# A change to a kernel

A Trainium2 kernel in raw Bass for eight cores. Each change is traced through the code before it is run; then its result is given, and at the end why.

## The inputs

From the reference program:

~~~python
kernel_name = 'mk_flamingo_gated_d2_seqx_r8_ea9c28'
~~~

The reference program's inputs, by name, type and shape, before any split over the cores:

~~~text
x: float32 [4, 256, 256]
ctx_1024: float32 [4, 256, 128]
g_xattn: float32 [2]
g_ffn: float32 [2]
L0_xattn_in_proj_w: float32 [256, 128]
L0_xattn_conv_w: float32 [256, 4]
L0_xattn_conv_b: float32 [256]
L0_xattn_x_proj_w: float32 [40, 256]
L0_xattn_dt_proj_w: float32 [256, 8]
L0_xattn_dt_proj_b: float32 [256]
L0_xattn_A_log: float32 [256, 16]
L0_xattn_D: float32 [256]
L0_ffn_gate_w: float32 [14, 256]
L0_ffn_cls_w: float32 [14, 256]
L0_ffn_extra_scale: float32 [14]
L0_ffn_extra_bias: float32 [14]
L0_ffn_wg: float32 [14, 176, 256]
L0_ffn_wu: float32 [14, 176, 256]
L0_ffn_wd: float32 [14, 256, 176]
L0_ffn_sg: float32 [352, 256]
L0_ffn_su: float32 [352, 256]
L0_ffn_sd: float32 [256, 352]
L1_xattn_in_proj_w: float32 [256, 128]
L1_xattn_conv_w: float32 [256, 1, 4]
L1_xattn_conv_b: float32 [256]
L1_xattn_x_proj_w: float32 [40, 256]
L1_xattn_dt_proj_w: float32 [256, 8]
L1_xattn_dt_proj_b: float32 [256]
L1_xattn_A_log: float32 [256, 16]
L1_xattn_D: float32 [256]
L1_ffn_router_w: float32 [16, 256]
L1_ffn_router_bias: float32 [16]
L1_ffn_Wu: float32 [16, 256, 128]
L1_ffn_Wg: float32 [16, 256, 128]
L1_ffn_Wd: float32 [16, 128, 256]
L1_ffn_Su: float32 [1, 256, 256]
L1_ffn_Sg: float32 [1, 256, 256]
L1_ffn_Sd: float32 [1, 256, 256]
~~~

## The kernel

This version passes the check below. Parts that the changes do not touch are left out, as marked.

~~~python
from contextlib import ExitStack
import concourse.bass as bass
from concourse import mybir
import numpy as np
F32 = mybir.dt.float32
BF16 = mybir.dt.bfloat16
F32R = mybir.dt.float32r
U32 = mybir.dt.uint32
ALU = mybir.AluOpType
ACT = mybir.ActivationFunctionType
AX_X = mybir.AxisListType.X
P = 128
CORES = 8
NB = 4
L = 256
D = 256
DCTX = 128
NH = D // P
OWN = L // NH
NS = 16
DR = 8
TAPS = 4
PAD = TAPS - 1
NQ = NS // 2
UNITS = 2 * NQ
GRP = 32
EXPERTS = (14, 16)
INTER = (176, 128)
SHARED = (352, 256)
PIECE = 256
HIDDEN = tuple(EXPERTS[y] * INTER[y] + SHARED[y] for y in range(2))
NP = tuple(HIDDEN[y] // PIECE for y in range(2))
WIDE = NH * 2 * PIECE
EPS = 1e-5
GU_BANKS = 3
STATES = 5
Z_NORM, X_NORM, NORMS = (0, 4), (2, 6), 7
HALF_NORMS = (Z_NORM[1], Z_NORM[1] + 1)
RW = (2 * EXPERTS[0], EXPERTS[1])
TOKENS = (NH, 1)
FFN = [(0, j, t) for j in range(NP[0] - 2) for t in range(NH)]
FFN += [(0, j, t) for t in range(NH) for j in range(NP[0] - 2, NP[0])]
FFN += [(1, j, 0) for j in range(NP[1])]
FIRST = (0, NP[0] * NH)
def columns(parts):
    out, at = {}, 0
    for name, n in parts:
        out[name] = (at, at + n)
        at += n
    return out, at
CONV, CONVCOLS = columns((("w_in", D), ("conv", NH * (TAPS + 1))))
PK, PKCOLS = columns((("D", NH), ("A_log", NH * NS), ("xp", NH * P), ("w_dt", D)))
CONST, CONSTCOLS = columns((("ident", P), ("iota", NS), ("router0", NH * RW[0]), ("router1", NH * RW[1])))
ROW, ROWCOLS = columns((("gates", 4), ("keep", NH), ("scale0", EXPERTS[0]), ("bias0", EXPERTS[0]),
                        ("bias1", EXPERTS[1])))
LAST_UNIT = NQ - 1
HIDDEN_LAG, TURN_LAG, DOWN_LAG = (0, 1), (2, 3), (3, 4)
HIDDEN_AT = {0: (0,), 1: (), 2: (), 3: (1,), 4: (2,), 5: (3, 4)}
GATE_UNIT = 2
LATE_AT = {0: "dt", 2: "dt_exp", 4: "z_norm"}
TURNED_AT = ({20: (18, 19), 21: (20,), 22: (21,)}, {})
DOWN_AT = ({21: (18, 19), 22: (20, 21)}, {11: (7, 8)})
HIDS = 3
EARLY_PLACES = 6
DOWN_SPLITS = [(1, j) for j in range(NP[1])]
SPLIT_LAG, EARLY_DOWNS, DOWN_SLOTS = 2, 4, (7, 11, 15, 20)
SCAN_STEP = 3
DOWN_PLACES = 6
def splits_before(i):
    return sum(1 for y, j, _ in FFN[:i] if (y, j) in DOWN_SPLITS)
def segments(y, j):
    out, f = [], j * PIECE
    while f < (j + 1) * PIECE:
        if f < SHARED[y]:
            e, end = EXPERTS[y], SHARED[y]
        else:
            e = (f - SHARED[y]) // INTER[y]
            end = SHARED[y] + (e + 1) * INTER[y]
        end = min(end, (j + 1) * PIECE)
        out.append((f - j * PIECE, end - j * PIECE, e))
        f = end
    return out
def order():
    o = []
    o.extend([("brep", 0), ("brep", 1), ("crep", 0), ("decay", 0), ("prep", 1), ("bmul", 0)])
    for g in range(NQ):
        o.append(("ccopy", g))
        if g + 1 < NQ:
            o.extend([("decay", g + 1), ("bmul", g + 1)])
        if g in LATE_AT and LATE_AT[g] != "dt":
            o.append((LATE_AT[g], 1))
        o.append(("scan", g))
        if g == GATE_UNIT:
            o.append(("factors", 0))
        if g + 2 < NQ:
            o.append(("brep", g + 2))
        if LATE_AT.get(g) == "dt":
            o.append(("dt", 1))
        o.append(("cmul", g))
        if g + 1 < NQ:
            o.append(("crep", g + 1))
        if g >= 1:
            o.append(("sum", g - 1))
    o.extend([("late", 0), ("sum", NQ - 1)])
    o.extend([("gate", 0), ("rest", 1), ("turn_y", 0), ("renorm", 0), ("turn_x", 0), ("x_parts", 0)])
    o.append(("skip", 1))
    slots, reps, creps = {}, {}, {}
    for p in range(NQ):
        k = SCAN_STEP + 2 * p
        reps[k] = [("brep", NQ + p)]
        creps[k + 1] = [("crep", NQ + p), ("ccopy", NQ + p)]
        for h in range(NH):
            slots.setdefault(k + h, []).extend([("half_decay", (NQ + p, h)), ("half_scan", (NQ + p, h))])
        slots.setdefault(k + 2, []).append(("cmul", NQ + p))
    for j in range(NP[1]):
        slots.setdefault(TOKENS[0] * j + SPLIT_LAG, []).extend([("hi", (1, j)), ("lo", (1, j))])
    for j in range(EARLY_DOWNS):
        slots.setdefault(DOWN_SLOTS[j], []).extend([("down_hi", (1, j)), ("down_lo", (1, j))])
    def ffn(y):
        n = NP[y] * TOKENS[y]
        def turn(steps):
            for m in steps:
                if 0 <= m < n:
                    o.extend([("turn_hid", FIRST[y] + m), ("hid_out", FIRST[y] + m)])
        def low(steps):
            o.extend([("hid_low", FIRST[y] + m) for m in steps if 0 <= m < n and FFN[FIRST[y] + m][:2] in DOWN_SPLITS])
        for k in range(max(DOWN_AT[y]) + 1):
            i = FIRST[y] + k
# ... lines 129 to 131 left out
            if k < n:
                if y == 0:
                    o.extend(creps.get(k, []))
                o.append(("gate_up", i))
                if y == 0:
                    o.extend(reps.get(k, []))
            elif y == 0:
                o.append(("x_first", 0))
# ... lines 140 to 181 left out
    return o
def wait(eng, sem, value):
    if value > 0:
        eng.wait_ge(sem, value)
def build(nc, x_in, ctx_in, conv_in, pack_in, wide_in, down_in, row_in, const_in, sel_in, out):
    with ExitStack() as stack:
        def sb(name, shape, dt=F32, on=stack):
            return on.enter_context(nc.sbuf_tensor(name, shape, dt))
        def ps(name, cols=512, on=stack):
            return on.enter_context(nc.psum_tensor(name, [P, cols], F32))
        def sem(name):
            return stack.enter_context(nc.semaphore(name))
# ... lines 194 to 211 left out
            sp_w = sb("sp_w", [P, 2, NH * L], on=softplus)
            sp_ln = sb("sp_ln", [P, 2, NH * L], on=softplus)
            sp_q = sb("sp_q", [P, 2, NH * L], on=softplus)
        assert DOWN_PLACES * 2 * D == 3 * 2 * NH * L
        down_hi = sb("down_hi", [P, DOWN_PLACES, 2 * D], F32R)
        du = sb("du", [P, 2, NH, L])
        skip = sb("skip", [P, 2, NH, L])
        state = sb("state", [P, STATES, NH * 2 * L])
        c_now = sb("c_now", [P, 2, 2 * L])
        acc = sb("acc", [P, NH, 2, OWN])
        acc_sum = sb("acc_sum", [P, NH, OWN])
        stat = sb("stat", [P, NORMS, 6])
        mv = sb("mv", [P, NORMS, 2])
        rstd = sb("rstd", [P, NORMS])
        minus_half = sb("minus_half", [P, 1])
        normed = sb("normed", [P, NH, D])
        z_shift = sb("z_shift", [P, 2, NH])
        z_normed = sb("z_normed", [P, NH, D])
        z_silu = sb("z_silu", [P, NH, L])
# ... lines 231 to 272 left out
        ps_b = ps("ps_b")
# ... lines 274 to 311 left out
        sp_part = sem("sp_part")
        delta_begun = sem("delta_begun")
        delta_ready = sem("delta_ready")
        du_ready = sem("du_ready")
        skip_ready = sem("skip_ready")
        brep_psum = sem("brep_psum")
        crep_psum = sem("crep_psum")
        c_copied = sem("c_copied")
        dbu_done = sem("dbu_done")
        decay_ready = sem("decay_ready")
        scan_done = sem("scan_done")
        weighted_by_pool = sem("weighted_by_pool")
        weighted_by_vector = sem("weighted_by_vector")
        scan_half = sem("scan_half")
        summed = sem("summed")
        acc_done = sem("acc_done")
        acc_pair = sem("acc_pair")
        acc_whole = sem("acc_whole")
        stat_done = sem("stat_done")
# ... lines 331 to 370 left out
        def pk(y, name):
            a, b = PK[name]
            return pack[y][:, a:b]
        def conv_col(y, name):
            a, b = CONV[name]
            return conv_w[y][:, a:b]
        def const_of(name):
            a, b = CONST[name]
            return const[:, a:b]
        def row_of(name):
            a, b = ROW[name]
            return row[:, a:b]
        ident, iota, keep = const_of("ident"), const_of("iota"), row_of("keep")
        router_w = [const_of(f"router{y}").rearrange("p (d n) -> p d n", d=NH) for y in range(2)]
        def flat(a):
            return a.rearrange("p a b -> p (a b)")
        def in_bank(y, h):
            return (ps_gu[0], ps_gu[1], ps_gu[2], ps_b)[2 * y + h]
        def proj_bank(y):
            return (ps_x, ps_out[0])[y]
        def logits_bank(y):
            return (ps_x, ps_out[1])[y]
        def dt_bank(y):
            return (ps_t, ps_out[0])[y]
        def gu_bank(i):
            return ps_gu[i % GU_BANKS] if i < FIRST[1] else (*ps_gu, ps_b)[(i - FIRST[1]) % (GU_BANKS + 1)]
        def gu_before(i):
            return i - GU_BANKS if i < FIRST[1] + GU_BANKS else i - GU_BANKS - 1
        def b_bank(g):
            return (ps_b, ps_x)[g % 2] if g < NQ else ps_b
        def c_bank(g):
            return ps_out[1][:, 0:2 * L] if g < NQ else ps_t[:, 2 * OWN:4 * OWN]
        def halves_done(g, h):
            return NQ + NH * (g - NQ) + h
        def turn_bank(t):
            return (ps_x, ps_t)[t]
        def turned(t):
            return turn_bank(t)[:, 0:D].rearrange("p (d n) -> p d n", d=NH)
        def hid_bank(i):
            return ps_x if FFN[i][:2] in DOWN_SPLITS and i % 2 else ps_t
        def hid_before(i):
            return next((m for m in reversed(range(i)) if hid_bank(m) is hid_bank(i)), None)
        def pool_weighted(g):
            return g + 1 if g < LAST_UNIT - 1 else g + 2
        def wait_weighted(eng, g):
            eng.wait_ge(weighted_by_pool, pool_weighted(g))
            if g == LAST_UNIT:
                eng.wait_ge(weighted_by_vector, 1)
        def state_read(g):
            return (summed, g + 1) if g < NQ else (acc_done, g - NQ + 1)
        def halve_conv(eng, ops, y):
            eng.wait_ge(conv_s[y], 16)
            ops.tensor_scalar(flat(conv_half[:, y]), conv_col(y, "conv"), 0.5, None, ALU.mult).then_inc(conv_halved[y], 1)
        def softplus_rest(eng, ops, y):
            eng.wait_ge(sp_round, y + 1)
            ops.tensor_tensor(sp_q[:, y], sp_w[:, y], sp_q[:, y], ALU.subtract).then_inc(sp_rest, 1)
        def less_high(eng, ops, y):
            eng.wait_ge(b_high, y + 1)
            eng.wait_ge(proj_copied, y + 1)
            ops.tensor_tensor(rest[2 * GRP:, y], rest[2 * GRP:, y], bstack[2 * GRP:, y], ALU.subtract).then_inc(b_rest, 1)
        def less_mid(eng, ops, y):
            eng.wait_ge(b_mid, y + 1)
            ops.tensor_tensor(bstack[3 * GRP:, y], rest[3 * GRP:, y], bstack[3 * GRP:, y],
                              ALU.subtract).then_inc(b_split, 1)
        def softplus_parts(y):
            return [slice(h * L, (h + 1) * L) for h in range(NH)] if y == 0 else [slice(0, NH * L)]
        def unit(g):
            return state[:, g % STATES].rearrange("p (h i l) -> p h i l", h=NH, i=2)
        def cmul(eng, ops, g, halves):
            c = c_now[:, g % 2].rearrange("p (i l) -> p i l", i=2).unsqueeze(1)
            eng.wait_ge(c_copied, g + 1)
            if g == LAST_UNIT:
                eng.wait_ge(scan_half, 1)
            else:
                eng.wait_ge(scan_done, g + 1)
            states = unit(g)[:, halves]
            return ops.tensor_tensor(states, states, c.broadcast_to([P, halves.stop - halves.start, 2, L]), ALU.mult)
# ... lines 448 to 450 left out
        def _(sp):
            def load(to, src, signal):
                sp.dma_start(to, src).then_inc(signal, 16)
            def raw(y, j):
                load(wide_raw[:, j, 1 - y], wide_in[y][j], raw_s[y][j])
            def down(y, j):
                load(down_w[:, j], down_in[y][j], down_s[j])
# ... lines 458 to 486 left out
            sp.wait_ge(stored, 16)
        @block.gpsimd
        def _(pool):
            nc.gpsimd.memset(idle[:], 0.0).then_inc(idle_set, 1)
            nc.gpsimd.memset(xdt[:], 1.0)
            nc.gpsimd.memset(ones[:], 1.0)
            nc.gpsimd.memset(minus_half[:], -0.5)
            for y in range(2):
                ins = nc.gpsimd.memset(cw[y][:, :, EXPERTS[y]:EXPERTS[y] + 1], 0.5)
            ins.then_inc(const_set, 1)
            def lo(j):
                pool.wait_ge(wide_hi_done, j + 1)
                nc.gpsimd.tensor_tensor(wide_hl[:, j, 0], wide_raw[:, j, 0], wide_hl[:, j, 1].bitcast(F32),
                                        ALU.subtract).then_inc(wide_lo_done, 1)
            def low_down(y, j):
                n = DOWN_SPLITS.index((y, j))
                pool.wait_ge(down_hi_done, n + 1)
                nc.gpsimd.tensor_tensor(down_lo[:, j], down_w[:, j], down_hi[:, n % DOWN_PLACES].bitcast(F32),
                                        ALU.subtract).then_inc(down_lo_done, 1)
            def weigh_u(y):
                pool.wait_ge(pack_s[y], 16)
                pool.wait_ge(u_ready, NH * (y + 1))
                for h in range(NH):
                    ins = nc.gpsimd.tensor_scalar(skip[:, y, h], u[:, y, h], pk(y, "D")[:, h:h + 1], None, ALU.mult)
                ins.then_inc(skip_ready, 1)
            def inverse_std(n):
                pool.wait_ge(eps_done, n + 1)
                nc.gpsimd.tensor_tensor(rstd[:, n:n + 1], rstd[:, n:n + 1], minus_half[:], ALU.pow).then_inc(rstd_done, 1)
            pool.wait_ge(const_set, 1)
            halve_conv(pool, nc.gpsimd, 1)
            less_high(pool, nc.gpsimd, 0)
            less_mid(pool, nc.gpsimd, 0)
            pool.wait_ge(du_ready, 1)
            pool.wait_ge(b_split, 1)
            weigh_u(0)
            for t in range(NH):
                inverse_std(Z_NORM[0] + t)
            def cmul_own(g):
                own = unit(g)[:, :, :, OWN:L]
                c = c_now[:, g % 2, 0:2 * OWN].rearrange("p (i l) -> p i l", i=2)
                pool.wait_ge(c_copied, g + 1)
                pool.wait_ge(scan_done, halves_done(g + 1, 0))
                ins = nc.gpsimd.tensor_tensor(acc[:] if g == NQ else own, own,
                                              c.unsqueeze(1).broadcast_to([P, NH, 2, OWN]), ALU.mult)
                ins.then_inc(weighted_by_pool, 1)
                wait_weighted(pool, g)
                if g == NQ:
                    pool.sem_inc(acc_done, 1)
                else:
                    pool.wait_ge(acc_done, g - NQ)
                    nc.gpsimd.tensor_tensor(acc[:], acc[:], own, ALU.add).then_inc(acc_done, 1)
            for what, arg in steps:
                if what == "cmul":
                    if arg < NQ:
                        whole = slice(0, NH)
                        parts = {LAST_UNIT - 1: (slice(0, 1), slice(1, NH)), LAST_UNIT: (slice(0, 1),)}.get(arg, (whole,))
                        for part in parts:
                            cmul(pool, nc.gpsimd, arg, part).then_inc(weighted_by_pool, 1)
                    else:
                        cmul_own(arg)
                elif what == "rest":
                    softplus_rest(pool, nc.gpsimd, arg)
                elif what == "skip":
                    weigh_u(arg)
# ... lines 551 to 554 left out
                elif what == "renorm":
                    for t in range(TOKENS[arg]):
                        inverse_std(X_NORM[arg] + t)
                elif what == "z_own":
                    for t in range(NH):
                        inverse_std(Z_NORM[1] + t)
        @block.scalar
        def _(act):
            def copy(to, src):
                return nc.scalar.activation(to, src, ACT.Identity)
            def hi(j):
                act.wait_ge(raw_s[1][j], 16)
                act.wait_ge(gu_psum, NH * (j + 1))
                copy(wide_hl[:, j, 1], wide_raw[:, j, 0]).then_inc(wide_hi_done, 1)
            def high_down(y, j):
                act.wait_ge(down_s[j], 16 * (y + 1))
                n = DOWN_SPLITS.index((y, j))
                if n < DOWN_PLACES:
                    act.wait_ge(du_ready, 2)
                else:
                    before = DOWN_SPLITS[n - DOWN_PLACES]
                    act.wait_ge(down_done, max(i for i, step in enumerate(FFN) if step[:2] == before) + 1)
                copy(down_hi[:, n % DOWN_PLACES], down_w[:, j]).then_inc(down_hi_done, 1)
            def first_tap(y):
                act.wait_ge(conv_halved[y], 1)
                for h in range(NH):
                    act.wait_ge(proj_psum, NH * y + h + 1)
                    nc.scalar.activation(xc[:, y, h], in_bank(y, h)[:, PAD:PAD + L], ACT.Identity,
                                         bias=conv_half[:, y, h, TAPS:TAPS + 1],
                                         scale=conv_half[:, y, h, PAD:PAD + 1]).then_inc(tap_begun, 1)
            def conv_out(y):
                for h in range(NH):
                    act.wait_ge(tap_done[h], PAD * (y + 1))
                    nc.scalar.activation(v_th[:, y, h * L:(h + 1) * L], xc[:, y, h], ACT.Tanh).then_inc(conv_tanh, 1)
            def proj_out(y):
                act.wait_ge(xdbl_psum, y + 1)
                act.wait_ge(const_set, 1)
                copy(xdt[0:DR, y], proj_bank(y)[0:DR, 0:L]).then_inc(xdt_ready, 1)
                copy(bstack[:, y], proj_bank(y)[:, 0:L]).then_inc(b_high, 1)
                copy(rest[2 * GRP:, y], proj_bank(y)[2 * GRP:, 0:L]).then_inc(proj_copied, 1)
            def dt_in(y):
                act.wait_ge(dt_psum, y + 1)
                nc.scalar.activation(sp_w[:, y], dt_bank(y)[:], ACT.Abs).then_inc(dt_abs, 1)
            def dt_exp_of(y):
                act.wait_ge(dt_abs, y + 1)
                nc.scalar.activation(sp_w[:, y], sp_w[:, y], ACT.Exp, scale=-1.0).then_inc(dt_exp, 1)
            def dt_log(y):
                act.wait_ge(dt_exp, y + 1)
                for part in softplus_parts(y):
                    nc.scalar.activation(sp_ln[:, y, part], sp_w[:, y, part], ACT.Ln,
                                         bias=ones[:, 0:1]).then_inc(dt_ln, 1)
# ... lines 606 to 608 left out
            def a_out(y):
                act.wait_ge(pack_s[y], 16)
                nc.scalar.activation(a_neg[:, y], pk(y, "A_log"), ACT.Exp).then_inc(a_exp, 1)
# ... lines 612 to 622 left out
            def half_decays(g, h):
                act.wait_ge(delta_ready, 2)
                act.wait_ge(a_ready, 2)
                act.wait_ge(edge_set, 3)
                act.wait_ge(scan_done, halves_done(g, h))
                for i in range(2):
                    n = h * NS + 2 * (g - NQ) + i
                    ins = nc.scalar.activation(ps_x[:, i * L + 1:(i + 1) * L], delta[:, 1, h, 1:L], ACT.Exp,
                                               scale=a_neg[:, 1, n:n + 1])
                ins.then_inc(decay_ready, 1)
            def decays(g):
                act.wait_ge(delta_ready, 1)
                act.wait_ge(a_ready, 1)
                if g == 0:
                    act.wait_ge(edge_set, 2)
                wait(act, scan_done, g - 1)
                for h in range(NH):
                    for i in range(2):
                        o, n = (h * 2 + i) * L, h * NS + 2 * g + i
                        ins = nc.scalar.activation(ps_decay[g % 2][:, o + 1:o + L], delta[:, 0, h, 1:L], ACT.Exp,
                                                   scale=a_neg[:, 0, n:n + 1])
                ins.then_inc(decay_ready, 1)
            for what, arg in steps:
                if what == "ccopy":
                    cols = 2 * L if arg < NQ else 2 * OWN
                    act.wait_ge(crep_psum, arg + 1)
                    if arg >= 2:
                        wait_weighted(act, arg - 2)
                    copy(c_now[:, arg % 2, 0:cols], c_bank(arg)).then_inc(c_copied, 1)
                elif what == "decay":
                    decays(arg)
                elif what == "half_decay":
                    half_decays(*arg)
                elif what == "hi":
                    hi(arg[1])
                elif what == "down_hi":
                    high_down(*arg)
                elif what == "prep":
                    a_out(1)
                    proj_out(1)
# ... lines 663 to 668 left out
                elif what == "dt":
                    dt_in(1)
                    copy(sp_w[:, 0], dt_bank(1)[:]).then_inc(dt_taken, 1)
                elif what == "dt_exp":
                    dt_exp_of(1)
# ... lines 674 to 694 left out
                elif what == "x_parts":
                    if arg:
                        act.wait_ge(xn_psum, NH + 1)
                        copy(xn_hi[:, :, 0:OWN], turned(0)).then_inc(xn_hi_ready, 1)
                        act.wait_ge(xn_lo_ready, 1)
                    for t in range(TOKENS[arg]):
                        act.wait_ge(xn_psum, NH * arg + t + 1)
                        copy(xn_next[:, :, t * P:(t + 1) * P], turned(t)).then_inc(xn_next_ready, 1)
                elif what == "scores":
                    if arg == 0:
# ... lines 705 to 712 left out
                elif what == "tanh":
                    act.wait_ge(gu_psum, arg + 1)
                    wait(act, hid_done, arg + 1 - HIDS)
                    nc.scalar.activation(th[:, arg % HIDS], gu_bank(arg)[:, 0:PIECE], ACT.Tanh,
                                         scale=0.5).then_inc(tanh_done, 1)
                elif what == "hid_out":
                    act.wait_ge(hid_psum, arg + 1)
                    wait(act, down_done, arg - 1)
                    to = hid_hi if FFN[arg][:2] in DOWN_SPLITS else hid_t
                    copy(flat(to[:, arg % 2]), hid_bank(arg)[:, 0:2 * P]).then_inc(hid_t_ready, 1)
        @block.tensor
        def _(pe):
            def in_proj(y):
                pe.wait_ge(conv_s[y], 16)
                pe.wait_ge(ctx_s[y], 16)
                for h in range(NH):
                    pe.matmul(in_bank(y, h)[:, 0:L + PAD], conv_col(y, "w_in")[:, h * P:(h + 1) * P], ctx_t[:, y],
                              start=True, stop=True).then_inc(proj_psum, 1)
            def proj(y):
                pe.wait_ge(pack_s[y], 16)
                for h in range(NH):
                    pe.wait_ge(u_ready, NH * y + h + 1)
                    mm = pe.matmul(proj_bank(y)[:, 0:L], pk(y, "xp")[:, h * P:(h + 1) * P], u[:, y, h],
                                   start=(h == 0), stop=(h == 1))
                mm.then_inc(xdbl_psum, 1)
            def dt(y):
                pe.wait_ge(xdt_ready, y + 1)
                if y:
                    pe.wait_ge(proj_copied, 2)
                for h in range(NH):
                    mm = pe.matmul(dt_bank(y)[:, h * L:(h + 1) * L], pk(y, "w_dt")[0:DR + 1, h * P:(h + 1) * P],
                                   xdt[0:DR + 1, y], start=True, stop=True)
                mm.then_inc(dt_psum, 1)
            def keep_warm(bank, n):
                for _ in range(n):
                    pe.matmul(bank[:], idle[:, 0:P], idle[:], start=True, stop=True)
# ... lines 749 to 756 left out
            def rep(bank, g, first, part, done):
                n = part.stop - part.start
                for i in range(2):
                    col = first + 2 * (g % NQ) + i
                    mm = pe.matmul(bank[:, i * n:(i + 1) * n], sel[:, col:col + 1].broadcast_to([P, P]),
                                   bstack[:, g // NQ, part], start=True, stop=True)
                mm.then_inc(done, 1)
            def add_up(g):
# ... lines 765 to 769 left out
                if g >= LAST_UNIT - 1:
                    for h in (range(NH) if g < LAST_UNIT else reversed(range(NH))):
                        if g == LAST_UNIT and h:
                            pe.wait_ge(weighted_by_vector, 1)
                        else:
                            pe.wait_ge(weighted_by_pool, pool_weighted(g) - (1 if g < LAST_UNIT and h == 0 else 0))
                        for i in range(2):
                            mm = pe.matmul(ps_out[0][:, h * L:(h + 1) * L], ident, unit(g)[:, h, i], start=False,
                                           stop=(g == LAST_UNIT and h == 0 and i == 1))
                else:
                    wait_weighted(pe, g)
                    for i in range(2):
                        mm = pe.matmul(ps_out[0][:], ident, unit(g)[:, :, i], start=False, stop=False)
                mm.then_inc(summed, 1)
            copies = [0]
            def turn(bank, tiles, done):
                for n, tile in enumerate(tiles):
                    mm = pe.transpose(bank[:, n * P:(n + 1) * P], tile, ident)
                mm.then_inc(done, 1)
            for what, arg in steps:
                if what == "brep":
                    pe.wait_ge(b_split, arg // NQ + 1)
                    if arg == 0:
                        pe.wait_ge(sel_s, 16)
                    wait(pe, dbu_done, arg - 1 if arg < NQ else halves_done(arg, 0))
                    rep(b_bank(arg), arg, 0, slice(0, L), brep_psum)
                elif what == "crep":
                    if arg == 0:
                        pe.wait_ge(b_split, 1)
                    else:
                        pe.wait_ge(c_copied, arg)
                    if arg >= NQ:
                        pe.wait_ge(hid_t_ready, SCAN_STEP + 1 + 2 * (arg - NQ) - TURN_LAG[0])
                    rep(c_bank(arg), arg, NS, slice(0, L) if arg < NQ else slice(OWN, L), crep_psum)
                    copies[0] = arg + 1
                elif what == "sum":
                    add_up(arg)
                elif what == "prep":
                    proj(1)
                elif what == "dt":
                    dt(1)
                elif what == "turn_y":
                    if arg:
                        keep_warm(ps_b, 8)
                        pe.wait_ge(mv_done, Z_NORM[1] + NH)
                        keep_warm(ps_b, 6)
                        pe.wait_ge(rstd_done, Z_NORM[1] + NH)
                        keep_warm(ps_b, 2)
                    for t in range(TOKENS[arg]):
# ... lines 819 to 835 left out
                elif what == "gate_up":
                    y, j, t = FFN[arg]
                    toks = slice(t * P, (t + 1) * P)
                    wait(pe, hid_done, gu_before(arg) + 1)
                    if y == 0:
                        if j == 0:
# ... lines 842 to 856 left out
                elif what == "turn_hid":
# ... lines 858 to 861 left out
                    if before is not None:
                        pe.wait_ge(hid_t_ready, before + 1)
                        wait(pe, hid_lo_ready, splits_before(before + 1))
                    for blk in range(2):
                        mm = pe.transpose(hid_bank(arg)[:, blk * P:(blk + 1) * P], hid[:, arg % HIDS, blk * P:(blk + 1) * P], ident)
# ... lines 867 to 887 left out
        def _(dve):
            def conv(y):
                dve.wait_ge(conv_halved[y], 1)
                for n, k in enumerate(reversed(range(PAD))):
                    for h in range(NH):
                        if n == 0:
                            dve.wait_ge(tap_begun, NH * y + h + 1)
                        else:
                            dve.wait_ge(tap_done[h], PAD * y + n)
                        nc.vector.scalar_tensor_tensor(out=xc[:, y, h], in0=in_bank(y, h)[:, k:k + L],
                                                       scalar=conv_half[:, y, h, k:k + 1], in1=xc[:, y, h],
                                                       op0=ALU.mult, op1=ALU.add).then_inc(tap_done[h], 1)
            def silu_conv(y):
                for h in range(NH):
                    dve.wait_ge(conv_tanh, NH * y + h + 1)
                    nc.vector.scalar_tensor_tensor(out=u[:, y, h], in0=v_th[:, y, h * L:(h + 1) * L], scalar=1.0,
                                                   in1=xc[:, y, h], op0=ALU.add, op1=ALU.mult).then_inc(u_ready, 1)
            def split_b(y, part):
                if part == 0:
                    less_high(dve, nc.vector, y)
                elif part == 1:
                    dve.wait_ge(b_rest, y + 1)
                    nc.vector.tensor_copy(bstack[2 * GRP:, y], rest[2 * GRP:, y]).then_inc(b_mid, 1)
                else:
                    less_mid(dve, nc.vector, y)
            def softplus_start(y):
                w, q = sp_w[:, y], sp_q[:, y]
                dve.wait_ge(dt_exp, y + 1)
                nc.vector.tensor_scalar(q, w, 1.0, -1.0, ALU.add, ALU.add).then_inc(sp_round, 1)
                if y == 0:
                    softplus_rest(dve, nc.vector, y)
            def softplus_part(y):
                dve.wait_ge(sp_rest, y + 1)
                raw = sp_w[:, 0] if y else dt_bank(0)[:]
                if y:
                    dve.wait_ge(dt_taken, 1)
                nc.vector.scalar_tensor_tensor(out=sp_q[:, y], in0=raw, scalar=0.0, in1=sp_q[:, y], op0=ALU.max,
                                               op1=ALU.add).then_inc(sp_part, 1)
            def softplus_end(y):
                dve.wait_ge(sp_part, y + 1)
                for n, part in enumerate(softplus_parts(y)):
                    dve.wait_ge(dt_ln, NH * y + n + 1)
                    ins = nc.vector.tensor_tensor(flat(delta[:, y])[:, part], sp_ln[:, y, part], sp_q[:, y, part], ALU.add)
                    ins.then_inc(delta_begun if y == n == 0 else delta_ready, 1)
            def delta_u(y):
                if y == 0:
                    dve.wait_ge(delta_begun, 1)
                    nc.vector.tensor_tensor(du[:, 0, 0], delta[:, 0, 0], u[:, 0, 0], ALU.mult)
                dve.wait_ge(delta_ready, y + 1)
                if y == 0:
                    nc.vector.tensor_tensor(du[:, 0, 1], delta[:, 0, 1], u[:, 0, 1], ALU.mult).then_inc(du_ready, 1)
                    return
                nc.vector.scalar_tensor_tensor(out=du[:, 1, :, 0:OWN], in0=delta[:, 1, :, 0:OWN], scalar=keep[:, 1:2],
                                               in1=u[:, 1, :, 0:OWN], op0=ALU.mult, op1=ALU.mult)
                nc.vector.tensor_tensor(du[:, 1, :, OWN:L], delta[:, 1, :, OWN:L], u[:, 1, :, OWN:L],
                                        ALU.mult).then_inc(du_ready, 1)
            holds = [0]
            def hold():
                nc.vector.memset(pause[:, holds[0]:holds[0] + 1], 0.0)
                holds[0] += 1
            def stats(n, src):
                hold()
                nc.vector.bn_stats(stat[:, n], src).then_inc(stat_done, 1)
            def moments(n, between=None):
                dve.wait_ge(stat_done, n + 1)
                hold()
                nc.vector.bn_aggr(mv[:, n], stat[:, n]).then_inc(mv_done, 1)
                if between:
                    between()
                dve.wait_ge(mv_done, n + 1)
                nc.vector.tensor_scalar(rstd[:, n:n + 1], mv[:, n, 1:2], EPS, 4.0 if n in HALF_NORMS else 1.0, ALU.add,
                                        ALU.mult).then_inc(eps_done, 1)
            def normalise(n, to, src):
                dve.wait_ge(mv_done, n + 1)
                dve.wait_ge(rstd_done, n + 1)
                return nc.vector.tensor_scalar(to, src, mv[:, n, 0:1], rstd[:, n:n + 1], ALU.subtract, ALU.mult)
# ... lines 964 to 972 left out
            def a_negate(y):
                dve.wait_ge(a_exp, y + 1)
                nc.vector.tensor_scalar(a_neg[:, y], a_neg[:, y], -1.0, None, ALU.mult).then_inc(a_ready, 1)
# ... lines 976 to 985 left out
            def shift(y, t):
                n = Z_NORM[y] + t
                dve.wait_ge(rstd_done, n + 1)
                nc.vector.scalar_tensor_tensor(out=z_shift[:, y, t:t + 1], in0=mv[:, n, 0:1], scalar=-1.0,
                                               in1=rstd[:, n:n + 1], op0=ALU.mult, op1=ALU.mult).then_inc(z_shifted, 1)
            def factors():
                for t in range(NH):
                    shift(0, t)
                dve.wait_ge(gate_tanh, 1)
                nc.vector.tensor_scalar(gate_f[:, 0:1], gate_f[:, 0:1], 0.5, None, ALU.mult).then_inc(gate_ready, 1)
            def late():
                dve.wait_ge(z_normed_s, 1)
                dve.wait_ge(z_tanh, 1)
                nc.vector.scalar_tensor_tensor(out=flat(z_silu[:]), in0=flat(z_silu[:]), scalar=1.0,
                                               in1=flat(z_normed[:]), op0=ALU.add, op1=ALU.mult).then_inc(z_silu_done, 1)
                softplus_start(1)
                dve.wait_ge(row_s, 16)
                dve.wait_ge(const_s, 16)
                dve.wait_ge(gate_ready, 1)
# ... lines 1005 to 1019 left out
            def sum_of_pairs():
                dve.wait_ge(acc_done, NQ)
                nc.vector.tensor_tensor(acc_sum[:], acc[:, :, 0], acc[:, :, 1], ALU.add).then_inc(acc_pair, 1)
                dve.wait_ge(acc_pair, 1)
                dve.wait_ge(skip_ready, 2)
                nc.vector.tensor_tensor(acc_sum[:], acc_sum[:], skip[:, 1, :, OWN:L], ALU.add).then_inc(acc_whole, 1)
            def add_ffn(t):
                dve.wait_ge(down_done, FFN.index((0, NP[0] - 1, t)) + 1)
                nc.vector.scalar_tensor_tensor(out=x[:, t], in0=ps_out[t][:, 0:D], scalar=gate_f[:, 2:3], in1=x[:, t],
                                               op0=ALU.mult, op1=ALU.add).then_inc(x_added, 1)
            def z_own():
                def pick(t):
                    dve.wait_ge(z_begun, t + 1)
                    nc.vector.scalar_tensor_tensor(out=z_pick[:, t], in0=x[:, t, OWN:D], scalar=keep[:, 1:2],
                                                   in1=z_pick[:, t], op0=ALU.mult, op1=ALU.add).then_inc(z_picked, 1)
# ... lines 1035 to 1055 left out
            def running(y, t):
                return x[:, t] if y == 0 else x_own[:]
# ... lines 1058 to 1078 left out
            def chain(ins):
                count[0] += 1
                ins.then_inc(router_step, 1)
                dve.wait_ge(router_step, count[0])
            def over(y, a):
                return a.unsqueeze(2).broadcast_to([P, TOKENS[y], EXPERTS[y]])
            def routed(y):
                return lg[:, 0:TOKENS[y], 0:EXPERTS[y]] if y else r_b[:, :, 0:EXPERTS[y]]
            def logits_out(y):
                nt = TOKENS[y]
                dve.wait_ge(logits_psum, y + 1)
                src = logits_bank(y)[:, 0:nt * 32].rearrange("p (t n) -> p t n", t=nt)[:, :, 0:RW[y]]
                nc.vector.tensor_copy(lg[:, 0:nt, 0:RW[y]], src).then_inc(logits_done, 1)
                if y == 0:
                    dve.wait_ge(logits_done, 1)
                    edges = ps_x[:].rearrange("p (i l) -> p i l", i=2)[:, :, 0:1]
                    nc.vector.memset(edges, 0.0).then_inc(edge_set, 1)
# ... lines 1096 to 1109 left out
            def softmax():
                e, total = r_e[:, 0:NH, 0:EXPERTS[0]], r_sum[:, 0:NH]
                dve.wait_ge(router_exp, 1)
                chain(nc.vector.tensor_reduce(total, e, AX_X, ALU.add))
                chain(nc.vector.reciprocal(total, total))
                count[0] += 1
                nc.vector.tensor_tensor(e, e, over(0, total), ALU.mult).then_inc(router_step, 1)
            def rank(y):
                nt, ne = TOKENS[y], EXPERTS[y]
                def wide(a):
                    return a.unsqueeze(1).broadcast_to([P, nt, ne])
# ... lines 1121 to 1135 left out
                for place, to in ((0, mk), (1, a)):
                    ins = nc.vector.tensor_tensor(to, wide(iota[:, 0:ne]),
                                                  top_f[:, 0:nt, place:place + 1].broadcast_to([P, nt, ne]), ALU.is_equal)
                chain(ins)
                chain(nc.vector.tensor_tensor(mk, mk, a, ALU.add))
# ... lines 1141 to 1152 left out
            def hidden(i):
                y, j, t = FFN[i]
                dve.wait_ge(silu_done, i + 1)
                if j:
                    dve.wait_ge(cw_ready, y + 1)
                wait(dve, hid_psum, i + 1 - HIDS)
                for f0, f1, e in segments(y, j):
                    ins = nc.vector.scalar_tensor_tensor(out=hid[:, i % HIDS, f0:f1],
                                                         in0=gu_bank(i)[:, PIECE + f0:PIECE + f1],
                                                         scalar=cw[y][:, t, e:e + 1], in1=th[:, i % HIDS, f0:f1],
                                                         op0=ALU.mult, op1=ALU.mult)
                ins.then_inc(hid_done, 1)
            for what, arg in steps:
                if what == "bmul":
                    dve.wait_ge(du_ready, 1)
                    dve.wait_ge(brep_psum, arg + 1)
                    if arg >= STATES:
                        dve.wait_ge(*state_read(arg - STATES))
                    b = b_bank(arg)[:].rearrange("p (i l) -> p i l", i=2)
                    nc.vector.tensor_tensor(unit(arg), du[:, 0].unsqueeze(2).broadcast_to([P, NH, 2, L]),
                                            b.unsqueeze(1).broadcast_to([P, NH, 2, L]), ALU.mult).then_inc(dbu_done, 1)
                elif what == "scan":
                    dve.wait_ge(dbu_done, arg + 1)
                    dve.wait_ge(decay_ready, arg + 1)
                    s, a = state[:, arg % STATES], ps_decay[arg % 2]
                    if arg == LAST_UNIT:
                        half = NH * L
                        nc.vector.tensor_tensor_scan(s[:, 0:half], a[:, 0:half], s[:, 0:half], 0.0, ALU.mult,
                                                     ALU.add).then_inc(scan_half, 1)
                        nc.vector.tensor_tensor_scan(s[:, half:], a[:, half:], s[:, half:], 0.0, ALU.mult,
                                                     ALU.add).then_inc(scan_done, 1)
                    else:
                        nc.vector.tensor_tensor_scan(s, a[:], s, 0.0, ALU.mult, ALU.add).then_inc(scan_done, 1)
                elif what == "half_scan":
                    g, h = arg
                    dve.wait_ge(du_ready, 2)
                    dve.wait_ge(brep_psum, g + 1)
                    dve.wait_ge(*state_read(g - STATES))
                    b = b_bank(g)[:].rearrange("p (i l) -> p i l", i=2)
                    nc.vector.tensor_tensor(unit(g)[:, h], du[:, 1, h].unsqueeze(1).broadcast_to([P, 2, L]), b,
                                            ALU.mult).then_inc(dbu_done, 1)
                    dve.wait_ge(dbu_done, halves_done(g, h) + 1)
                    dve.wait_ge(decay_ready, halves_done(g, h) + 1)
                    s = state[:, g % STATES, h * 2 * L:(h + 1) * 2 * L]
                    nc.vector.tensor_tensor_scan(s, ps_x[:], s, 0.0, ALU.mult, ALU.add).then_inc(scan_done, 1)
                elif what == "cmul" and arg == LAST_UNIT:
                    dve.wait_ge(c_copied, arg + 1)
                    dve.wait_ge(scan_done, arg + 1)
                    c = c_bank(arg).rearrange("p (i l) -> p i l", i=2)
                    nc.vector.tensor_tensor(unit(arg)[:, 1], unit(arg)[:, 1], c, ALU.mult).then_inc(weighted_by_vector, 1)
                elif what == "factors":
                    factors()
# ... lines 1205 to 1247 left out
                elif what == "add_ffn":
                    dve.wait_ge(down_done, len(FFN))
                    nc.vector.scalar_tensor_tensor(out=x_own[:], in0=ps_out[0][:, 0:D], scalar=gate_f[:, 3:4],
                                                   in1=x_own[:], op0=ALU.mult, op1=ALU.add).then_inc(x_added, 1)
def kernel(**inp):
# ... lines 1253 to 1258 left out
    def halves(a):
        return a.reshape(NH, P, -1).transpose(1, 0, 2)
    def packed(y):
        g = lambda n: v[f"L{y}_xattn_{n}"]
        proj = g("x_proj_w").T
        w_dt = np.concatenate([g("dt_proj_w").T, g("dt_proj_b")[None, :], zeros((P - DR - 1, D), np.float32)], 0)
        parts = [halves(g("D")[:, None]), halves(g("A_log")),
                 halves(np.concatenate([proj[:, :DR], zeros((D, GRP - DR), np.float32)] + [proj[:, DR:]] * 3, 1)),
                 w_dt]
        return np.concatenate([p.reshape(P, -1) for p in parts], 1)
    def conv_weights(y):
        g = lambda n: v[f"L{y}_xattn_{n}"]
        taps = np.concatenate([g("conv_w").reshape(D, TAPS), g("conv_b")[:, None]], 1)
        return np.concatenate([g("in_proj_w").T, halves(taps).reshape(P, -1)], 1)
    def expert_weights(gate, up, down):
        n = gate.shape[1] // PIECE
        w = np.stack([gate, up], 1).reshape(NH, P, 2, n, PIECE).transpose(3, 1, 0, 2, 4).reshape(n, P, -1)
        d = down.reshape(n, 2, P, D).transpose(0, 2, 1, 3).reshape(n, P, -1)
        return w, d
# ... lines 1278 to 1287 left out
    shared = {
        "conv0": conv_weights(0), "conv1": conv_weights(1), "pack0": packed(0), "pack1": packed(1),
        "wide0": wide0, "wide1": wide1, "down0": down0, "down1": down1,
        "const": np.concatenate([np.eye(P, dtype=np.float32), np.tile(np.arange(NS, dtype=np.float32), (P, 1)),
# ... lines 1292 to 1296 left out
    def of_core(core):
        b, half = divmod(core, NH)
        ctx = v["ctx_1024"][b].T
        whole = np.concatenate([zeros((DCTX, PAD), np.float32), ctx], 1)
        window = np.concatenate([zeros((DCTX, OWN + PAD), np.float32), ctx[:, :OWN]], 1) if half == 0 else whole
        own = {"x": v["x"][b].reshape(NH, P, D).transpose(1, 0, 2), "ctx": np.stack([whole, window], 1),
               "row": np.concatenate([v["g_xattn"], v["g_ffn"], np.array([1 - half, half], np.float32),
                                      f("extra_scale"), f("extra_bias"), f1("router_bias")])[None, :]}
        arrays = {**shared, **{n: np.ascontiguousarray(a) for n, a in own.items()}}
        return {n + "_in": a for n, a in arrays.items()}
    per_core = [of_core(c) for c in range(CORES)]
    nc = _bacc.Bacc("TRN2", target_bir_lowering=False, num_devices=CORES)
    aps = {n: nc.dram_tensor(n, a.shape, _mybir.dt.from_np(a.dtype), kind="ExternalInput").ap()
           for n, a in per_core[0].items()}
    out = nc.dram_tensor("out", (P, D), _mybir.dt.float32, kind="ExternalOutput").ap()
# ... lines 1312 to 1317 left out
~~~

## The check

Each version is built for the chip and then run in the instruction-level simulator with its race detector on. The run must end, and the outputs must be finite and agree with the reference within bounds. A version can fail by a data race, a semaphore race, a deadlock, NaN or inf, wrong values, a read of memory that it has not written, or a refusal by the build. The simulator fills memory that was never written with NaN and refuses most reads of bytes that still belong to an earlier tile.

## Change 1, to the kernel above

~~~diff
--- before.py
+++ after.py
@@ -54,6 +54,7 @@
 ROW, ROWCOLS = columns((("gates", 4), ("keep", NH), ("scale0", EXPERTS[0]), ("bias0", EXPERTS[0]),
                         ("bias1", EXPERTS[1])))
 LAST_UNIT = NQ - 1
+POOL_UNITS = (2, 5)
 HIDDEN_LAG, TURN_LAG, DOWN_LAG = (0, 1), (2, 3), (3, 4)
 HIDDEN_AT = {0: (0,), 1: (), 2: (), 3: (1,), 4: (2,), 5: (3, 4)}
 GATE_UNIT = 2
@@ -82,21 +83,31 @@
     return out
 def order():
     o = []
-    o.extend([("brep", 0), ("brep", 1), ("crep", 0), ("decay", 0), ("prep", 1), ("bmul", 0)])
+    o.extend([("brep", 0), ("brep", 1), ("crep", 0), ("decay", 0), ("bmul", 0), ("brep", 2), ("b_copy", 2),
+              ("decay", 1), ("ccopy", 0), ("prep", 1), ("bmul", 1)])
     for g in range(NQ):
-        o.append(("ccopy", g))
-        if g + 1 < NQ:
-            o.extend([("decay", g + 1), ("bmul", g + 1)])
+        if g:
+            o.append(("ccopy", g))
+        if 0 < g < NQ - 1:
+            o.append(("decay", g + 1))
+        if 0 < g < NQ - 1 and g + 1 not in POOL_UNITS:
+            o.append(("bmul", g + 1))
         if g in LATE_AT and LATE_AT[g] != "dt":
             o.append((LATE_AT[g], 1))
+        if g == 2:
+            o.extend([("brep", g + 2), ("brep", g + 3), ("b_copy", g + 3)])
         o.append(("scan", g))
         if g == GATE_UNIT:
             o.append(("factors", 0))
-        if g + 2 < NQ:
+        if g == 1 or 3 < g < NQ - 2:
             o.append(("brep", g + 2))
+        if g == 0:
+            o.append(("bmul", POOL_UNITS[0]))
         if LATE_AT.get(g) == "dt":
             o.append(("dt", 1))
         o.append(("cmul", g))
+        if g == 2:
+            o.append(("bmul", POOL_UNITS[1]))
         if g + 1 < NQ:
             o.append(("crep", g + 1))
         if g >= 1:
@@ -218,6 +229,7 @@
         skip = sb("skip", [P, 2, NH, L])
         state = sb("state", [P, STATES, NH * 2 * L])
         c_now = sb("c_now", [P, 2, 2 * L])
+        b_now = sb("b_now", [P, 2 * L])
         acc = sb("acc", [P, NH, 2, OWN])
         acc_sum = sb("acc_sum", [P, NH, OWN])
         stat = sb("stat", [P, NORMS, 6])
@@ -318,6 +330,8 @@
         crep_psum = sem("crep_psum")
         c_copied = sem("c_copied")
         dbu_done = sem("dbu_done")
+        b_copied = sem("b_copied")
+        dbu_by_pool = sem("dbu_by_pool")
         decay_ready = sem("decay_ready")
         scan_done = sem("scan_done")
         weighted_by_pool = sem("weighted_by_pool")
@@ -402,6 +416,12 @@
             return ps_out[1][:, 0:2 * L] if g < NQ else ps_t[:, 2 * OWN:4 * OWN]
         def halves_done(g, h):
             return NQ + NH * (g - NQ) + h
+        def pool_units(g):
+            return sum(1 for n in POOL_UNITS if n <= g)
+        def units_by_vector(g):
+            return g + 1 - pool_units(g)
+        def half_units_by_vector(g, h):
+            return halves_done(g, h) - len(POOL_UNITS)
         def turn_bank(t):
             return (ps_x, ps_t)[t]
         def turned(t):
@@ -519,8 +539,6 @@
             pool.wait_ge(du_ready, 1)
             pool.wait_ge(b_split, 1)
             weigh_u(0)
-            for t in range(NH):
-                inverse_std(Z_NORM[0] + t)
             def cmul_own(g):
                 own = unit(g)[:, :, :, OWN:L]
                 c = c_now[:, g % 2, 0:2 * OWN].rearrange("p (i l) -> p i l", i=2)
@@ -535,8 +553,21 @@
                 else:
                     pool.wait_ge(acc_done, g - NQ)
                     nc.gpsimd.tensor_tensor(acc[:], acc[:], own, ALU.add).then_inc(acc_done, 1)
+            def bmul(g):
+                b = b_now[:].rearrange("p (i l) -> p i l", i=2)
+                pool.wait_ge(du_ready, 1)
+                pool.wait_ge(b_copied, pool_units(g))
+                if g >= STATES:
+                    pool.wait_ge(*state_read(g - STATES))
+                nc.gpsimd.tensor_tensor(unit(g), du[:, 0].unsqueeze(2).broadcast_to([P, NH, 2, L]),
+                                        b.unsqueeze(1).broadcast_to([P, NH, 2, L]), ALU.mult).then_inc(dbu_by_pool, 1)
             for what, arg in steps:
-                if what == "cmul":
+                if what == "bmul" and arg in POOL_UNITS:
+                    bmul(arg)
+                    if arg == POOL_UNITS[0]:
+                        for t in range(NH):
+                            inverse_std(Z_NORM[0] + t)
+                elif what == "cmul":
                     if arg < NQ:
                         whole = slice(0, NH)
                         parts = {LAST_UNIT - 1: (slice(0, 1), slice(1, NH)), LAST_UNIT: (slice(0, 1),)}.get(arg, (whole,))
@@ -649,6 +680,11 @@
                     if arg >= 2:
                         wait_weighted(act, arg - 2)
                     copy(c_now[:, arg % 2, 0:cols], c_bank(arg)).then_inc(c_copied, 1)
+                elif what == "b_copy":
+                    act.wait_ge(brep_psum, arg + 1)
+                    if arg > POOL_UNITS[0]:
+                        act.wait_ge(dbu_by_pool, pool_units(arg) - 1)
+                    copy(b_now[:], b_bank(arg)[:]).then_inc(b_copied, 1)
                 elif what == "decay":
                     decays(arg)
                 elif what == "half_decay":
@@ -791,7 +827,12 @@
                     pe.wait_ge(b_split, arg // NQ + 1)
                     if arg == 0:
                         pe.wait_ge(sel_s, 16)
-                    wait(pe, dbu_done, arg - 1 if arg < NQ else halves_done(arg, 0))
+                    if arg >= NQ:
+                        pe.wait_ge(dbu_done, half_units_by_vector(arg, 0))
+                    elif arg - 2 in POOL_UNITS:
+                        pe.wait_ge(b_copied, pool_units(arg - 2))
+                    elif arg >= 2:
+                        pe.wait_ge(dbu_done, units_by_vector(arg - 2))
                     rep(b_bank(arg), arg, 0, slice(0, L), brep_psum)
                 elif what == "crep":
                     if arg == 0:
@@ -1163,7 +1204,7 @@
                                                          op0=ALU.mult, op1=ALU.mult)
                 ins.then_inc(hid_done, 1)
             for what, arg in steps:
-                if what == "bmul":
+                if what == "bmul" and arg not in POOL_UNITS:
                     dve.wait_ge(du_ready, 1)
                     dve.wait_ge(brep_psum, arg + 1)
                     if arg >= STATES:
@@ -1172,7 +1213,10 @@
                     nc.vector.tensor_tensor(unit(arg), du[:, 0].unsqueeze(2).broadcast_to([P, NH, 2, L]),
                                             b.unsqueeze(1).broadcast_to([P, NH, 2, L]), ALU.mult).then_inc(dbu_done, 1)
                 elif what == "scan":
-                    dve.wait_ge(dbu_done, arg + 1)
+                    if arg in POOL_UNITS:
+                        dve.wait_ge(dbu_by_pool, pool_units(arg))
+                    else:
+                        dve.wait_ge(dbu_done, units_by_vector(arg))
                     dve.wait_ge(decay_ready, arg + 1)
                     s, a = state[:, arg % STATES], ps_decay[arg % 2]
                     if arg == LAST_UNIT:
@@ -1191,7 +1235,7 @@
                     b = b_bank(g)[:].rearrange("p (i l) -> p i l", i=2)
                     nc.vector.tensor_tensor(unit(g)[:, h], du[:, 1, h].unsqueeze(1).broadcast_to([P, 2, L]), b,
                                             ALU.mult).then_inc(dbu_done, 1)
-                    dve.wait_ge(dbu_done, halves_done(g, h) + 1)
+                    dve.wait_ge(dbu_done, half_units_by_vector(g, h) + 1)
                     dve.wait_ge(decay_ready, halves_done(g, h) + 1)
                     s = state[:, g % STATES, h * 2 * L:(h + 1) * 2 * L]
                     nc.vector.tensor_tensor_scan(s, ps_x[:], s, 0.0, ALU.mult, ALU.add).then_inc(scan_done, 1)
~~~

### Trace

1. The diff, hunk by hunk.
 - `POOL_UNITS = (2, 5)` is a new constant.
 - `order()` moves `prep`, `brep 2`, `decay 1` and `ccopy 0` in the prologue, adds `b_copy 2` and `b_copy 5`, and moves some `brep` and `bmul` steps.
 - `b_now` is a new [P, 512] F32 buffer. `b_copied` and `dbu_by_pool` are new semaphores.
 - `pool_units`, `units_by_vector` and `half_units_by_vector` are index helpers.
 - Pool's two `inverse_std(Z_NORM[0] + t)` calls move behind its first `bmul`, and Pool gains `bmul`.
 - ScalarE gains `b_copy`.
 - PE's `brep` waits change. VectorE skips pool units, and the `scan` and `half_scan` waits change.

2. Generated order, run by hand.
 - Prologue: brep0, brep1, crep0, decay0, bmul0, brep2, b_copy2, decay1, ccopy0, prep, bmul1.
 - g=0: scan0, bmul2, dt, cmul0, crep1.
 - g=1: ccopy1, decay2, scan1, brep3, cmul1, crep2, sum0.
 - g=2: ccopy2, decay3, bmul3, dt_exp, brep4, brep5, b_copy5, scan2, factors, cmul2, bmul5, crep3, sum1.
 - g=3: ccopy3, decay4, bmul4, scan3, cmul3, crep4, sum2.
 - g=4: ccopy4, decay5, z_norm, scan4, brep6, cmul4, crep5, sum3.
 - g=5: ccopy5, decay6, bmul6, scan5, brep7, and so on. g=6: decay7, bmul7, scan6.
 - Each of brep, bmul, decay and ccopy 0..7 appears once, in rising order, so `brep_psum >= arg + 1` keeps its meaning.

3. Do the `dbu_done` counts fit? VectorE increments for units 0, 1, 3, 4, 6, 7 with values 1 to 6.
 - `units_by_vector(g) = g + 1 - pool_units(g)` gives 1, 2, 3, 4, 5, 6 for those units, so scans 0, 1, 3, 4, 6, 7 wait for their own product.
 - Scans 2 and 5 wait `dbu_by_pool` 1 and 2.
 - For half (8, 0), `half_units_by_vector` is 8 - 2 = 6, and the scan waits 7, the increment just issued. (8, 1) waits 8, (9, 0) waits 9.
 Each new semaphore has one incrementing engine, so no wait on it can be met by another engine's increment.

4. Is a B bank overwritten while still read? `b_bank` is `ps_b` for even units and `ps_x` for odd below `NQ`, and `ps_b` for every later unit.
 - brep2 waits `dbu_done` 1, brep3 waits 2.
 - brep4 follows unit 2, whose only PSUM reader is now ScalarE: `pe.wait_ge(b_copied, pool_units(arg - 2))` is 1.
 - brep5 waits `units_by_vector(3)` = 3 (bmul3), brep6 waits 4 (bmul4), brep7 waits `b_copied` 2.
 - brep8 waits 6, past bmul6 and bmul7; brep9 waits 8.
 Does ScalarE read a bank together with VectorE? b_copy2 follows brep2, which followed bmul0 on `ps_b`; b_copy5 follows brep5, which followed bmul3 on `ps_x`. bmul4 needs `brep_psum` 5, written after `b_copied` 1. The Trainium skill's PSUM page counts even two reads of one bank × quadrant as a collision, and no such pair is left unordered.

5. `b_now`: the first writer is b_copy2, and Pool reads after `b_copied` 1. b_copy5 overwrites it after `act.wait_ge(dbu_by_pool, 1)`, which is Pool's completion of bmul2. Pool's bmul5 waits `b_copied` 2. First read and reuse are both covered.

6. State slots. Unit 2 takes slot 2 for the first time. Unit 5 takes slot 0, and Pool waits `state_read(0)` = (`summed`, 1); sum0 itself follows Pool's weighting of unit 0. bmul7 on slot 2 waits `summed` 3. The Trainium skill's GPSIMD page warns that consecutive Pool instructions are no barrier between Q7 cores. Here cmul2 writes slot 2 while bmul5 writes slot 0, and cmul5 reaches slot 0 only through scan5's `scan_done`.

7. decay1 now precedes prep on ScalarE. Did prep's waits protect its PSUM destination? The definition of `ps_decay` is left out; it may share banks with `ps_gu` and `ps_t`, which conv(1) reads through `in_bank(1, 0)` and softplus through `dt_bank(0)`.
 - Printed ScalarE prep begins `a_out(1)`, `proj_out(1)`, and the latter waits `xdbl_psum` 2. That needs `u_ready` 4, hence `conv_tanh` from `conv_out(1)`, which must therefore sit ahead of the step loop on the same queue. `conv_out(1)` waits `tap_done[h]` 6 for both halves, so conv(1) has finished.
 - `delta_ready` 1 covers softplus part 0.
 - b_copy2 ahead of decay1 waits `brep_psum` 3, and matmuls complete in order, so earlier PE work in those banks is done.
 - `edge_set` 2 was awaited by decay0.
 The move leaves no opening.

8. Can the new prologue lock? b_copy2 needs brep2, which needs bmul0, which needs `du_ready` 1 and brep0. bmul0 now stands before prep. PE's proj(1) comes after brep2, and ScalarE's proj_out(1) after ccopy0 (crep0 is done). Anything VectorE awaits from proj_out(1) can arrive without bmul1. No cycle appears.

9. `inverse_std` for norms 0 and 1 now runs after Pool's bmul2. Does anything needed for bmul2 await `rstd_done`? The printed user of norms 0 and 1 is `shift(0, t)` in `factors` at g=2, after scan2 has already awaited bmul2. `eps_done` comes from VectorE code whose call site is left out; Pool waited for it before its first cmul, and still does.

10. Middle and late trips.
 - b_copy5 needs brep5, needing bmul3, which is ahead of scan2 on VectorE and needs only brep3 and slot 3.
 - PE's sum0 before brep4 needs cmul0: Pool reaches it after bmul2 and the inverses.
 - Pool's bmul5 needs `summed` 1, already behind PE's brep5.
 - scan5 needs decay6's predecessor decay5, which awaits `scan_done` 4; scan3 supplies it.
 - bmul6 needs brep6, which needs bmul4, and `summed` 2.
 - crep3 needs ccopy2, which needs `weighted_by_pool` 1.
 All of these resolve.

11. Legality. Pool's product has SBUF operands only: `du`, `b_now`, `state`. That respects GpSimd having no PSUM path. Its [P, 2, 2, 256] broadcast form resembles Pool's existing cmul. The b_copy is an Identity activation from one PSUM bank to SBUF. `b_now` adds 2048 bytes per partition; the total cannot be formed because many allocations are left out.

12. Left-out lines: other uses of `dbu_done`, for example within `add_up` or the `turn_y` steps, are not visible and are not guessed at.

13. Weighing. No printed line yields a fault. The riskiest new access is ScalarE's read of `ps_b` and `ps_x` into `b_now` against later reps and copies; it is closed by `pe.wait_ge(b_copied, pool_units(arg - 2))` and `act.wait_ge(dbu_by_pool, pool_units(arg) - 1)`. The forecast is a pass, with remaining doubt about the unseen space total and unseen waits.

Verdict before the run: it passes the check (chance of passing: 82 in 100).

### Result

The version passed the check. It also gave the right result on a Trainium2 chip.

## Why change 1 passed

A near version failed with a data race:

~~~text
PsumBankConflict: PSUM bank conflict (core 0): DVE READ(ps_b) and the earlier PE WRITE(ps_b) both use PSUM bank 6, partitions 0-31, and nothing orders them: the earlier instruction is PE instruction #43 and engine DVE is only synchronized with PE instructions through #41.
Prior Instruction I-878 :  PE Matmult out=[dt.float32@ps_b_set+256:[[512, 128], [1, 256]]] in=[dt.bfloat16@bstack_set:[[512, 128], [1, 256]], dt.bfloat16@sel_set+9:[[32, 128], [0, 128]]] start_tensor_calc=True stop_tensor_calc=True tile_size=(128, 128) tile_position=(0, 0)  update:S[brep_psum]++1
[cut]
~~~

From that version to this one:

~~~diff
--- before.py
+++ after.py
@@ -91,16 +91,14 @@
         if 0 < g < NQ - 1:
             o.append(("decay", g + 1))
-        if g + 1 == POOL_UNITS[1]:
-            o.append(("brep", g + 2))
-        elif g + 1 < NQ and g and g + 1 not in POOL_UNITS:
+        if 0 < g < NQ - 1 and g + 1 not in POOL_UNITS:
             o.append(("bmul", g + 1))
         if g in LATE_AT and LATE_AT[g] != "dt":
             o.append((LATE_AT[g], 1))
         if g == 2:
-            o.extend([("brep", POOL_UNITS[1]), ("b_copy", POOL_UNITS[1])])
+            o.extend([("brep", g + 2), ("brep", g + 3), ("b_copy", g + 3)])
         o.append(("scan", g))
         if g == GATE_UNIT:
             o.append(("factors", 0))
-        if 0 < g < NQ - 2 and g + 2 not in (POOL_UNITS[1], POOL_UNITS[1] + 1):
+        if g == 1 or 3 < g < NQ - 2:
             o.append(("brep", g + 2))
         if g == 0:
~~~

A counting semaphore names a rep only if the reps issue in the order the counts assume. VectorE's `bmul` step and ScalarE's `b_copy` wait for `brep_psum` at `arg + 1`, so `order()` must emit brep 0 to 7 in rising order; that rule comes from the code. The easiest place to break it is g=2, where unit 5's early copy pulls its rep forward. The passing line `o.extend([("brep", g + 2), ("brep", g + 3), ("b_copy", g + 3)])` emits brep4, then brep5.

The near version appended `("brep", POOL_UNITS[1])` there before scan2, and brep4 only after `factors`. The order was 0, 1, 2, 3, 5, 4, so brep5 made the count 5 and brep4 made it 6. `bmul4` waits for 5, so brep5 released it while brep4 could still be writing `ps_b`.

The message fits. `sel_set+9` with `ps_b_set+256` is `first + 2 * (g % NQ) + i` = 2·4 + 1: brep4's second matmul, #43. DVE was ordered only through #41, which fits brep5's last matmul, the one that raises the count to 5. The printed part does not name the DVE read, but of the printed VectorE reads of `ps_b` only bmul4 waits for that count of 5. The Trainium skill's PSUM page likewise makes a PE write against a VectorE read in one bank and quadrant a collision. The near version on a chip: not run.

The trace in hindsight. The forecast was right. Step 2 decided it: it ran the order by hand and tied "in rising order" to `brep_psum >= arg + 1`, the property the near version lost. Step 4's waits, recounted, are 1, 2, `b_copied` 1, 3, 4, `b_copied` 2, 6 and 8, as stated. Step 13 named bank reuse as the riskiest access, while the near version broke on rep order; step 2 had closed that. One clause of step 2 is false: `bmul` is not in rising order over both engines, because g=2 emits bmul5 before g=3 emits bmul4. It does no harm, since bmul5 is Pool's and counts on `dbu_by_pool`, while VectorE's own `bmul` steps still rise. Step 7 reasoned about the place of `conv_out(1)` and the `ps_decay` layout, whose lines are left out. The pass in the simulator and on the chip settles the doubts of steps 11 and 12 about space and unseen waits for this version.

To carry over. When a change reorders the producers behind one counting semaphore, write out the new issue order and check that each waiter's count is reached by its own producer. A rep issued early for one unit shifts the count for the unit it overtakes.
